# A change to a kernel

A Trainium2 kernel in raw Bass. Each change is traced through the code before it is run; then its result is given, and at the end why.

## The inputs

The reference program's inputs, by name, type and shape:

~~~text
L0_attn_x: float32 [8, 512, 128]
L0_attn_Wq: float32 [128, 128]
L0_attn_bq: float32 [128]
L0_attn_Wk: float32 [128, 128]
L0_attn_bk: float32 [128]
L0_attn_Wv: float32 [128, 128]
L0_attn_bv: float32 [128]
L0_attn_gamma: float32 [128]
L0_attn_beta: float32 [128]
L0_ffn_ln_scale: float32 [128]
L0_ffn_ln_bias: float32 [128]
L0_ffn_attn_w: float32 [128, 128]
L0_ffn_attn_b: float32 [128]
L0_ffn_gate_w: float32 [8, 128]
L0_ffn_w1: float32 [8, 128, 512]
L0_ffn_b1: float32 [8, 512]
L0_ffn_w2: float32 [8, 512, 128]
L0_ffn_b2: float32 [8, 128]
L0_ffn_next_w: float32 [128, 128]
L0_ffn_next_b: float32 [128]
~~~

## The kernel

This version passes the check below. Parts that the changes do not touch are left out, as marked.

~~~python
from contextlib import ExitStack
import concourse.bass as bass
from concourse import mybir
F32 = mybir.dt.float32
BF16 = mybir.dt.bfloat16
I32 = mybir.dt.int32
ALU = mybir.AluOpType
ACT = mybir.ActivationFunctionType
AX = mybir.AxisListType
P = 128
B, T, C = 8, 512, 128
HEADS, DH = 16, 8
E, HID = 8, 512
MB = 2
NT = B * T // P
TB = T // P
STEPS = B // MB
MT = NT // MB
LOADS = ((0, 2 * TB), (2 * TB, 2 * TB), (4 * TB, NT - 4 * TB))
GROUPS = ((0, 4 * TB), (4 * TB, 2 * TB), (6 * TB, 2 * TB))
FIRST = {t0 // TB: k for k, (t0, n) in enumerate(GROUPS)}
EC = T // 2
HC = HID // P
G = 4
NG = HEADS // G
PARTS = 3
VW = DH + 1
SPLIT = PARTS * PARTS * DH
MROW = SPLIT
LIVE = MROW + 1 + PARTS
BLOCK = 3
BAR_ROWS = 48
STACK = LIVE + BAR_ROWS
assert BAR_ROWS * BLOCK >= P and STACK <= P
QROWS = PARTS * DH + 1 + PARTS
BAR_KEYS = (0.0, 2.0 ** -37, 2.0 ** 13, 2.0 ** 63)
BAR_QUERIES = (-2.0 ** 62, -2.0 ** 12, -2.0 ** -38)
# ... lines 38 to 44 stand in the diff
TOP12 = -4096
class Tokens:
    def __init__(self, eng):
        self.eng, self.counts = eng, {}
    def next(self, sem, n=1):
        key = id(sem)
        count = self.counts.get(key, (sem, 0))[1] + n
        self.counts[key] = (sem, count)
        return count
    def settle(self):
        for sem, count in self.counts.values():
            self.eng.sem_inc(sem, -count)
        self.counts = {}
def rsqrt_newton(link, dve, y, t, a, steps):
    link(dve.tensor_scalar(t.bitcast(I32), a.bitcast(I32), 1, None, ALU.logical_shift_right))
    link(dve.tensor_scalar(y.bitcast(I32), t.bitcast(I32), -1, RSQRT_SEED, ALU.mult, ALU.add))
    for _ in range(steps):
        link(dve.tensor_tensor(t, y, y, ALU.mult))
        link(dve.tensor_tensor(t, t, a, ALU.mult))
        link(dve.tensor_scalar(t, t, -0.5, 1.5, ALU.mult, ALU.add))
        link(dve.tensor_tensor(y, y, t, ALU.mult))
def row_sum(link, dve, total, s16, s8, s4, s2, src):
    add = dve.tensor_tensor
    link(dve.tensor_reduce(s16, src.rearrange("p n (k l) -> p n l k", l=16), AX.X, ALU.add))
    v = s16.rearrange("p n (a b l) -> p n a b l", a=2, b=2)
    link(add(s8, v[:, :, :, 0, :], v[:, :, :, 1, :], ALU.add))
    link(add(s4, s8[:, :, 0, :], s8[:, :, 1, :], ALU.add))
    v = s4.rearrange("p n (a b) -> p n a b", b=2)
    link(add(s2, v[:, :, :, 0], v[:, :, :, 1], ALU.add))
# ... lines 74 to 77 left out
def build_program(nc, ctx, x, wq, wk, wv, wattn, wnext, w1, w2, cols, rows, out):
    def sb(name, shape, dt=F32, where=ctx):
        return where.enter_context(nc.sbuf_tensor(name, shape, dt))
    def sem(name):
        return ctx.enter_context(nc.semaphore(name))
    x_tiles = x.rearrange("b (n p) c -> p (b n) c", p=P)
    out_tiles = out.rearrange("b (n p) c -> p (b n) c", p=P)
    q_dram = nc.dram_tensor("q_scratch", (B, QROWS, HEADS, T), BF16, kind="Internal").ap()
    k_dram = nc.dram_tensor("k_scratch", (B, 2 * PARTS - 1, DH, HEADS, T), BF16, kind="Internal").ap()
    mask_dram = nc.dram_tensor("mask_scratch", (NT, P), BF16, kind="Internal").ap()
    x_all = sb("x_all", [P, NT, C])
    xn_all = sb("xn_all", [P, NT, C])
    gate_all = sb("gate_all", [P, NT, C])
    v_all = sb("v_all", [P, NT, HEADS * VW])
    zero_all = sb("zero_all", [P, NT])
    live_all = sb("live_all", [P, NT])
    ones_b = sb("ones_b", [PARTS, T], BF16)
    ident = sb("ident", [P, P])
    ident_b = sb("ident_b", [P, P], BF16)
    bar_q = sb("bar_q", [BAR_ROWS, T], BF16)
    bar_k = sb("bar_k", [BAR_ROWS, T], BF16)
    q_fixed = sb("q_fixed", [HEADS, 1 + PARTS, T], BF16)
    rows_sb = sb("rows_sb", [P, 4, C])
    half = sb("half", [P, 2, C])
    UNIT_DMAS = 16 * (2 * PARTS + 1)
    w1_room, w2_room = sb("w1_room", [P, E * HID]), sb("w2_room", [P, E * HC * C])
    assert NG * G * T == 2 * E * HID == 2 * E * HC * C
    w1_sb = w1_room[:, :].rearrange("p (e h) -> p e h", e=E)
    w2_sb = w2_room[:, :].rearrange("p (e j d) -> p e j d", e=E, j=HC)
    def stack_of(room):
        return room[:, :].bitcast(BF16).rearrange("p (g h t) -> p g h t", g=NG, h=G)
    q_own, k_own = sb("q_own", [P, E * HID]), sb("k_own", [P, E * HID])
# ... lines 110 to 116 stand in the diff
            n = QROWS if r == PARTS - 1 else PARTS * DH
            src = q_dram[bass.ds(b, 1), 0:n, G * g:G * g + G, :].rearrange("b r h t -> (b r) (h t)")
            sp.dma_start(qx[par][PARTS * DH * r:PARTS * DH * r + n, g].rearrange("p h t -> p (h t)"),
                         src).then_inc(stack_in[par][g], 16)
    def load_keys(sp, b, par, g):
        for r in range(PARTS):
            src = k_dram[bass.ds(b, 1), r:r + PARTS, :, G * g:G * g + G, :].rearrange("b p d h t -> (b p d) (h t)")
            sp.dma_start(kx[par][PARTS * DH * r:PARTS * DH * (r + 1), g].rearrange("p h t -> p (h t)"),
                         src).then_inc(stack_in[par][g], 16)
    def load_mask(sp, b, par, g, done):
# ... lines 127 to 138 stand in the diff
        def s1(name, shape, dt=F32):
            return sb(name, shape, dt, one)
        wq_sb, wk_sb, wv_sb = s1("wq_sb", [P, C]), s1("wk_sb", [P, C]), s1("wv_sb", [P, C])
        wattn_sb, wnext_sb = s1("wattn_sb", [P, C]), s1("wnext_sb", [P, C])
        cols_sb = s1("cols_sb", [P, cols.shape[1]])
        bq, bk, ln_scale, ln_bias, attn_b = (cols_sb[:, k:k + 1] for k in range(5))
        b2 = [cols_sb[:, 5 + e:6 + e] for e in range(E)]
        b1 = [[cols_sb[:, 5 + E + HC * e + j:6 + E + HC * e + j] for j in range(HC)] for e in range(E)]
        ones_p = s1("ones_p", [P, P], BF16)
        bias_rest = s1("bias_rest", [P, 2, C])
        bias_part = s1("bias_part", [P, PARTS, 2, C], BF16)
        bias_rows = s1("bias_rows", [P, 2, C], BF16)
        s16, s8, s4 = s1("s16", [P, NT, 16]), s1("s8", [P, NT, 2, 4]), s1("s4", [P, NT, 4])
        s2 = s1("s2", [P, NT, 2])
        win = s1("win", [P, NT, 4])
        small = s1("small", [P, 16, NT])
        cen, work = xn_all, gate_all
        quo = s1("quo", [P, TB, C])
        qhi = s1("qhi", [P, TB, C])
        qlo = s1("qlo", [P, TB, C])
        xl_st = s1("xl_st", [P, 2, TB, C])
        shift = s1("shift", [P, NT])
        xnT = s1("xnT", [P, 2, T])
        xlT = s1("xlT", [P, T])
        xaT = s1("xaT", [P, T])
        hid = s1("hid", [P, 2, HC, EC])
        eoT = s1("eoT", [P, T])
        full = s1("full", [P, 2, T])
        rest = s1("rest", [P, 2, T])
        mask_b = s1("mask_b", [P, NT], BF16)
        maskT = s1("maskT", [NT, P], BF16)
        parts = s1("parts", [P, 2, 2, PARTS, T], BF16)
        TRX, TRL, QB, KB, VB, XB, H0B = range(7)
        x_in = [sem(f"x_in{k}") for k in range(len(LOADS))]
# ... lines 173 to 194 left out
            "mask_ready", "maskT_done", "maskT_ready", "mask_out"))
        mean, var, a, v2, y, y2, t, t2, s, sh, sl, r, nr, rem, t3 = (small[:, k, :] for k in range(15))
        def store_parts(sp, i, o):
            for k in range((PARTS, 2 * PARTS - 1)[o]):
                part = k_dram[i:i + 1, k] if o == 1 else q_dram[i:i + 1, DH * k:DH * k + DH]
                dst = part.rearrange("b d h t -> (b h) d t")
                sp.dma_start(dst, parts[:, i % 2, o, k % PARTS, :]).then_inc(parts_out[i % 2][o], 16)
            if o == 0:
                sp.dma_start(q_dram[i, PARTS * DH:QROWS].rearrange("r h t -> h r t"),
                             q_fixed[:, :, :]).then_inc(parts_out[i % 2][0], 16)
        with nc.Block() as block:
            @block.sync
            def _(sp):
                for k, (t0, n) in enumerate(LOADS):
                    sp.dma_start(x_all[:, t0:t0 + n, :], x_tiles[:, t0:t0 + n, :]).then_inc(x_in[k], 16)
                    if k == 0:
                        sp.dma_start(rows_sb[:, :, :],
                                     rows.unsqueeze(0).broadcast_to([P, 4, C])).then_inc(rows_in, 16)
                    if k == 1:
                        for dst, src in ((wq_sb, wq), (wk_sb, wk), (wattn_sb, wattn), (wv_sb, wv), (wnext_sb, wnext)):
                            sp.dma_start(dst[:, :], src).then_inc(w_in, 16)
                        sp.dma_start(cols_sb[:, :], cols).then_inc(w_in, 16)
                sp.dma_start(w1_sb, w1.rearrange("e d h -> d e h")).then_inc(w_ffn_in, 16)
                sp.dma_start(w2_sb.rearrange("p e j d -> p (e j) d"),
                             w2.rearrange("e (j p) d -> p (e j) d", p=P)).then_inc(w_ffn_in, 16)
                tok = Tokens(sp)
                for i in range(B - 1):
                    sp.wait_ge(low_ready, tok.next(low_ready))
                    for o in range(2):
# ... lines 224 to 230 stand in the diff
            @block.gpsimd
            def _(pool):
                pool.memset(ident[:, :], 0.0).then_inc(blank, 1)
                pool.memset(ident_b[:, :], 0.0).then_inc(blank, 1)
                pool.memset(ones_p[:, :], 1.0).then_inc(blank, 1)
                pool.memset(ones_b[:, :], 1.0).then_inc(blank, 1)
                pool.memset(bias_rows[:, :, :], 0.0).then_inc(blank, 1)
                pool.memset(q_fixed[:, :, :], 0.0).then_inc(blank, 1)
                pool.wait_ge(blank, 6)
                pool.memset(q_fixed[:, 0, :], 1.0).then_inc(blank, 1)
                for unit in (ident, ident_b):
                    pool.affine_select(out=unit[:, :], in_=unit[:, :], compare_op=ALU.not_equal, fill=1.0, base=0,
                                       pattern=[[-1, P]], channel_multiplier=1).then_inc(blank, 1)
                pool.memset(v_all[:, :, :].rearrange("p n (h w) -> p n h w", w=VW)[:, :, :, DH], 1.0).then_inc(blank, 1)
                pool.wait_ge(blank, 10)
                pool.sem_inc(consts, 2)
                chain = [0]
                def link(ins):
                    chain[0] += 1
                    ins.then_inc(pool_self, 1)
                    pool.wait_ge(pool_self, chain[0])
                pool.wait_ge(rows_in, 16)
                both = rows_sb[:, 0:2, :]
                link(pool.tensor_copy(bias_part[:, 0], both))
                link(pool.tensor_tensor(bias_rest[:, :, :], both, bias_part[:, 0], ALU.subtract))
                link(pool.tensor_copy(bias_part[:, 1], bias_rest[:, :, :]))
                link(pool.tensor_tensor(bias_part[:, 2], bias_rest[:, :, :], bias_part[:, 1], ALU.subtract))
                for p in range(PARTS):
                    on_p = slice(32 * p, 32 * p + 1)
                    link(pool.tensor_copy(bias_rows[on_p, :, :], bias_part[on_p, p]))
                pool.sem_inc(bias_ready, 1)
                def below(bar, k, value, sign=1):
                    link(pool.affine_select(out=bar[:, 0:P], in_=bar[:, 0:P], compare_op=ALU.is_ge, fill=value,
                                            base=-k * sign, pattern=[[sign, P]], channel_multiplier=-BLOCK * sign))
                def bar_rows():
# ... lines 266 to 272 left out
                    for bar in (bar_k, bar_q):
                        ins = pool.tensor_copy(bar[:, P:T].rearrange("p (n t) -> p n t", t=P),
                                               bar[:, 0:P].unsqueeze(1).broadcast_to([BAR_ROWS, TB - 1, P]))
# ... lines 276 to 279 left out
                def second_roots(group):
                    at = slice(group[0], group[0] + group[1])
                    for _ in range(3):
# ... lines 283 to 286 left out
                    if group == GROUPS[0]:
# ... lines 288 to 294 left out
                def first_roots(tok, group):
                    at = slice(group[0], group[0] + group[1])
                    a_, y_, t_, u_, s_, sh_, sl_, rem_ = (v[:, at] for v in (a, y, t, t3, s, sh, sl, rem))
                    pool.wait_ge(seeds_ready, tok.next(seeds_ready))
                    for _ in range(3):
# ... lines 300 to 315 left out
                def root_halves(group):
                    at = slice(group[0], group[0] + group[1])
                    halves(s[:, at], sh[:, at], sl[:, at], t[:, at], t3[:, at])
                    pool.sem_inc(roots_ready, 1)
                def totals(tok, i):
                    at = slice(TB * i, TB * i + TB)
# ... lines 322 to 332 left out
                for i in range(B):
                    if i == 0:
                        pool.wait_ge(seeds_ready, tok.next(seeds_ready))
                    if i in FIRST:
                        second_roots(GROUPS[FIRST[i]])
                    totals(tok, i)
                    if i == 2:
                        root_halves(GROUPS[1])
                    if i == 5:
                        root_halves(GROUPS[2])
                    if i == 1:
                        first_roots(tok, GROUPS[1])
                    if i == 4:
                        first_roots(tok, GROUPS[2])
                pool.wait_ge(maskT_ready, 1)
                pool.dma_start(mask_dram, maskT[:, :]).then_inc(mask_out, 16)
                pool.wait_ge(mask_out, 16)
                for g in range(NG):
                    load_mask(pool, 0, 0, g, mask_in)
                pool.wait_ge(mask_in, 16 * NG)
                for g in range(NG):
                    pool.sem_inc(stack_in[0][g], 16)
                pool.sem_inc(blank, -10)
            @block.vector
            def _(dve):
                chain = [0]
                def link(ins):
                    chain[0] += 1
                    ins.then_inc(dve_self, 1)
                    dve.wait_ge(dve_self, chain[0])
                tt = dve.tensor_tensor
                def means(group):
                    at = slice(group[0], group[0] + group[1])
# ... lines 366 to 376 stand in the diff
                    link(tt(var[:, at], win[:, at, 0], win[:, at, 1], ALU.add))
                    link(tt(var[:, at], var[:, at], win[:, at, 2], ALU.add))
                    link(tt(var[:, at], var[:, at], win[:, at, 3], ALU.add))
                    link(dve.tensor_scalar(a[:, at], var[:, at], 1.0 / C, 1e-5, ALU.mult, ALU.add))
                    link(dve.tensor_scalar(v2[:, at], var[:, at], (1.0 + 1e-5) / C, 1e-5 * 1e-5, ALU.mult, ALU.add))
                def seeds(group):
                    at = slice(group[0], group[0] + group[1])
                    both, bits, first = small[:, 2:4, at], small[:, 6:8, at], small[:, 4:6, at]
                    link(dve.tensor_scalar(bits.bitcast(I32), both.bitcast(I32), 1, None, ALU.logical_shift_right))
                    link(dve.tensor_scalar(first.bitcast(I32), bits.bitcast(I32), -1, RSQRT_SEED, ALU.mult, ALU.add))
                    dve.sem_inc(seeds_ready, 1)
                def roots(group):
                    at = slice(group[0], group[0] + group[1])
                    a_, y_, t_, s_, sh_, sl_, r_, nr_, rem_ = (v[:, at] for v in (a, y, t, s, sh, sl, r, nr, rem))
                    seeds(group)
                    for _ in range(3):
                        link(tt(t_, y_, y_, ALU.mult))
                        link(tt(t_, t_, a_, ALU.mult))
                        link(dve.tensor_scalar(t_, t_, -0.5, 1.5, ALU.mult, ALU.add))
                        link(tt(y_, y_, t_, ALU.mult))
                    link(tt(s_, a_, y_, ALU.mult))
                    link(dve.tensor_scalar(sh_.bitcast(I32), s_.bitcast(I32), TOP12, None, ALU.bitwise_and))
                    link(tt(sl_, s_, sh_, ALU.subtract))
                    link(tt(t_, sh_, sh_, ALU.mult))
                    link(tt(rem_, a_, t_, ALU.subtract))
                    link(tt(t_, sh_, sl_, ALU.mult))
                    link(dve.scalar_tensor_tensor(out=rem_, in0=t_, scalar=-2.0, in1=rem_, op0=ALU.mult, op1=ALU.add))
                    link(tt(t_, sl_, sl_, ALU.mult))
                    link(tt(rem_, rem_, t_, ALU.subtract))
# ... lines 406 to 412 left out
                def inverses(tok, group):
                    at = slice(group[0], group[0] + group[1])
# ... lines 415 to 417 left out
                def quotients(i):
                    tiles = slice(TB * i, TB * i + TB)
                    cu, wu = cen[:, tiles, :], work[:, tiles, :]
                    link(tt(quo[:, :, :], cu, r[:, tiles].unsqueeze(2).broadcast_to([P, TB, C]), ALU.mult))
                    link(dve.tensor_scalar(qhi[:, :, :].bitcast(I32), quo[:, :, :].bitcast(I32), TOP12, None, ALU.bitwise_and))
                    link(tt(qlo[:, :, :], quo[:, :, :], qhi[:, :, :], ALU.subtract))
                    for in0, by, in1, op, dst in (
                            (qhi, sh, cu, ALU.subtract, wu), (qlo, sh, wu, ALU.add, wu),
                            (qhi, sl, wu, ALU.add, wu), (qlo, sl, wu, ALU.add, wu),
                            (wu, nr, quo, ALU.add, xn_all[:, tiles, :])):
                        for k in range(TB):
                            at = TB * i + k
                            ins = dve.scalar_tensor_tensor(out=dst[:, k, :], in0=in0[:, k, :], scalar=by[:, at:at + 1],
                                                           in1=in1[:, k, :], op0=ALU.mult, op1=op)
                        link(ins)
                    dve.sem_inc(xn_ready, 1)
                def sums(i):
                    tiles = slice(TB * i, TB * i + TB)
                    dve.tensor_reduce(s16[:, tiles, :], xn_all[:, tiles, :].rearrange("p n (k l) -> p n l k", l=16),
                                      AX.X, ALU.add).then_inc(lanes_ready, 1)
                def masks():
                    dve.wait_ge(sums_ready, B)
                    link(dve.tensor_scalar(zero_all[:, :], rem[:, :], 0.0, None, ALU.is_equal))
                    link(dve.tensor_scalar(live_all[:, :], zero_all[:, :], -1.0, 1.0, ALU.mult, ALU.add))
                    dve.tensor_scalar(mask_b[:, :], zero_all[:, :], -BIG, None, ALU.mult).then_inc(mask_ready, 1)
                def rests(tok, i):
                    dve.wait_ge(split_ready, tok.next(split_ready, 2))
                    tt(rest[:, :, :], full[:, :, :], parts[:, i % 2, :, 0, :], ALU.subtract).then_inc(rest_ready, 1)
                    dve.wait_ge(rest_ready, i + 1)
                def lows(tok, i):
                    dve.wait_ge(mid_ready, tok.next(mid_ready))
                    tt(parts[:, i % 2, :, 2, :], rest[:, :, :], parts[:, i % 2, :, 1, :],
                       ALU.subtract).then_inc(low_ready, 1)
# ... lines 451 to 464 stand in the diff
                    if i in FIRST and i > 0:
                        inverses(tok, GROUPS[FIRST[i]])
                    quotients(i)
# ... lines 468 to 480 stand in the diff
                lows(tok, B - 1)
                link(dve.memset(banks[:, OT, :], 0.0))
                dve.wait_ge(rows_in, 16)
                link(dve.tensor_scalar(half[:, :, :], rows_sb[:, 2:4, :], 0.5, None, ALU.mult))
            @block.scalar
            def _(act):
                act.wait_ge(w_in, 16 * 6)
                act.wait_ge(consts, 1)
                act.sem_inc(vb_free, 1)
                for s in range(2):
                    act.sem_inc(parts_out[s][0], 16 * STORES[0])
                    act.sem_inc(parts_out[s][1], 16 * STORES[1])
                def second_norm(tok, i):
                    act.wait_ge(sums_ready, tok.next(sums_ready))
                    for k in range(TB):
                        ins = act.activation(xl_st[:, i % 2, k, :], xn_all[:, TB * i + k, :], ACT.Identity,
                                             bias=shift[:, TB * i + k:TB * i + k + 1],
                                             scale=y2[:, TB * i + k:TB * i + k + 1])
                    ins.then_inc(xl_ready, 1)
                def norm_out(tok, n):
                    act.wait_ge(trx_done, tok.next(trx_done))
                    act.activation(xnT[:, n % 2, :], banks[:, TRX, :], ACT.Copy).then_inc(xnT_ready, 1)
                def second_out(tok):
                    act.wait_ge(trl_done, tok.next(trl_done))
                    act.activation(xlT[:, :], banks[:, TRL, :], ACT.Identity, bias=ln_bias,
                                   scale=ln_scale).then_inc(xlT_ready, 1)
                def product_out(tok):
                    act.wait_ge(xa_done, tok.next(xa_done))
                    act.activation(xaT[:, :], banks[:, XB, :], ACT.Identity, bias=attn_b).then_inc(xaT_ready, 1)
                def gelu_out(tok, i):
# ... lines 511 to 513 left out
                    if i < B - 1:
# ... lines 515 to 527 left out
                def values_out(tok, i):
                    act.wait_ge(v_done, tok.next(v_done))
                    at = slice(TB * i, TB * i + TB)
# ... lines 531 to 542 left out
                for i in range(B):
                    n, last = i % STEPS, i == B - 1
# ... lines 545 to 575 left out
            def _(pe):
# ... lines 577 to 605 left out
                def bias_first(row):
                    return mm(banks[:, VB, :], ones_p[:, :],
                              bias_rows[:, row:row + 1, :].broadcast_to([P, TB, C]), start=True, stop=False)
                def hold(n):
                    for _ in range(n):
                        mm(banks[:, TRX, :], ones_p[:, :], bias_rows[:, 0:1, :].broadcast_to([P, TB, C]),
# ... lines 612 to 628 left out
                for i in range(B):
# ... lines 630 to 632 left out
                    if i == B - 1:
# ... lines 634 to 655 left out
                    if i < B - 1:
                        hold(LATE_ROWS.get(i + 1, 0))
# ... lines 658 to 660 left out
                    if i < B - 1:
                        attn_product(tok, i + 1)
                hold(IDLE_PRODUCTS)
    with ExitStack() as two:
        def s2b(name, shape, dt=F32):
            return sb(name, shape, dt, two)
        SCHUNKS = ([(3, (h,)) for h in range(G)] + [(2, (h,)) for h in range(G)]
                   + [(1, (0, 1)), (1, (2, 3)), (0, tuple(range(G)))])
        KCHUNKS = ([((0, (h,)),) for h in range(G)] + [((2, (0, 1)),), ((2, (2, 3)),)]
                   + [((1, (h,)), (3, (h,))) for h in range(G)])
# ... lines 671 to 673 left out
        for c, parts_of in enumerate(KCHUNKS):
            at = c * T
            for k, heads in parts_of:
                for h in heads:
                    KPLACE[k, h] = at
                    at += T - P * k
            assert at == (c + 1) * T
        UNITS = B * NG
# ... lines 682 to 687 left out
        vg = s2b("vg", [P, NG, TB, G, VP])
        pt = s2b("pt", [P, NK * T])
        mx = s2b("mx", [P, 2, G, TB])
        mneg = s2b("mneg", [P, 2, G * TB])
        mparts = s2b("mparts", [P, 2, P], BF16)
        mT = s2b("mT", [PARTS * G * TB, 2, P], BF16)
        ots = s2b("ots", [P, T])
        rec = s2b("rec", [P, TB, G, 2])
# ... lines 696 to 706 left out
        s_done, s_free = sem("s_done"), sem("s_free")
        mparts_ready, mt_done, mT_ready = (sem(n) for n in ("mparts_ready", "mt_done", "mT_ready"))
        st_done, exp_done = sem("st_done"), sem("exp_done")
        early_free, late_free = sem("early_free"), sem("late_free")
        ot_done, ots_ready, otr_done = sem("ot_done"), sem("ots_ready"), sem("otr_done")
        dve_self, act_self, pool_self = sem("dve_self2"), sem("act_self2"), sem("pool_self2")
        stats_ready, res_free, out_ready, out_stored = (sem(n) for n in (
            "stats_ready", "res_free", "out_ready", "out_stored"))
        tanh_ready, gate_free = sem("tanh_ready"), sem("gate_free")
        factors_ready, half_out = sem("factors_ready"), sem("half_out")
        with nc.Block() as block:
            @block.sync
            def _(sp):
                def maxima(tok, par, g):
                    sp.wait_ge(mT_ready, tok.next(mT_ready))
                    sp.dma_start(qx[par][MROW + 1:LIVE, g].rearrange("p h (n t) -> p (h n) t", t=P),
                                 mT[:, g % 2, :]).then_inc(mrow_in[g % 2], 16)
                def load(b, par, g):
                    load_queries(sp, b, par, g)
                    load_keys(sp, b, par, g)
                    load_mask(sp, b, par, g, stack_in[par][g])
                def batch(tok, b):
                    par, last = b % 2, b == B - 1
                    if b == B - 3:
                        for s in range(2):
                            for o in range(2):
                                sp.wait_ge(parts_out[s][o], 16 * STORES[o] * (B // 2 + 1))
                    for g in range(NG):
                        if g < NG - 1:
                            maxima(tok, par, g + 1)
# ... lines 737 to 743 stand in the diff
                        store(tok, b - 1)
                        for k in range(0, TB, 2):
                            sp.wait_ge(half_out, k // 2 + 1)
                            sp.dma_start(out_tiles[:, b * TB + k:b * TB + k + 2, :],
                                         mixed[:, k:k + 2, :]).then_inc(out_stored, 16)
                        sp.wait_ge(out_stored, 16 * (B - 1) + 32)
                def store(tok, b):
                    sp.wait_ge(out_ready, tok.next(out_ready))
# ... lines 752 to 761 stand in the diff
            @block.gpsimd
            def _(pool):
                tt = pool.tensor_tensor
                chain = [0]
                def link(ins):
                    chain[0] += 1
                    ins.then_inc(pool_self, 1)
                    pool.wait_ge(pool_self, chain[0])
                def maxima(u):
                    pool.wait_ge(s_free, released(u))
                    part = [mparts[:, u % 2, G * TB * p:G * TB * (p + 1)] for p in range(PARTS)]
                    link(pool.tensor_scalar(mneg[:, 0], mx[:, u % 2].rearrange("p h n -> p (h n)"), -1.0, None, ALU.mult))
                    link(pool.tensor_copy(part[0], mneg[:, 0]))
                    link(tt(mneg[:, 1], mneg[:, 0], part[0], ALU.subtract))
                    link(pool.tensor_copy(part[1], mneg[:, 1]))
                    tt(part[2], mneg[:, 1], part[1], ALU.subtract).then_inc(mparts_ready, 1)
                def values_in(b, g):
                    pool.tensor_copy(vg[:, g, :, :, VW * (g % 2):VW * (g % 2 + 1)],
                                     v_all[:, b * TB:b * TB + TB, G * VW * g:G * VW * (g + 1)].rearrange(
                                         "p n (h w) -> p n h w", w=VW))
                def normalise(tok):
                    var, y = seed[:, 0], seed[:, 1]
                    pool.wait_ge(stats_ready, tok.next(stats_ready))
                    for _ in range(3):
                        link(tt(newton[:, :], y, y, ALU.mult))
                        link(tt(newton[:, :], newton[:, :], var, ALU.mult))
                        link(pool.tensor_scalar(newton[:, :], newton[:, :], -0.5, 1.5, ALU.mult, ALU.add))
                        link(tt(y, y, newton[:, :], ALU.mult))
                    link(tt(mix[:, 0], res[:, :, :], aggr[:, :, 0:1].broadcast_to([P, TB, C]), ALU.subtract))
                    link(tt(mix[:, 1], mix[:, 0], y.unsqueeze(2).broadcast_to([P, TB, C]), ALU.mult))
# ... lines 792 to 797 left out
                def scaled():
                    link(tt(mix[:, 0], mix[:, 1], half[:, 0:1, :].broadcast_to([P, TB, C]), ALU.mult))
                    link(tt(mix[:, 1], mix[:, 0], half[:, 1:2, :].broadcast_to([P, TB, C]), ALU.add))
# ... lines 801 to 807 left out
                def last_factors(tok, b):
                    at = bass.ds(b * TB, TB)
                    link(tt(mix[:, 1], gate[:, :, :], half[:, 1:2, :].broadcast_to([P, TB, C]), ALU.mult))
                    link(tt(mix[:, 1], mix[:, 1], x_all[:, at, :], ALU.add))
                    link(tt(mix[:, 0], gate[:, :, :], half[:, 0:1, :].broadcast_to([P, TB, C]), ALU.mult))
                    pool.wait_ge(out_stored, 16 * b)
                    pool.sem_inc(factors_ready, 1)
                def batch(tok, b):
                    first, last = b == 0, b == B - 1
                    for g in range(NG):
                        if not (last and g >= NG - 2):
                            maxima(NG * b + g + 2)
                        if g == 0 and not first:
                            values_in(b, NG - 1)
                        if g > 0 and not last:
                            values_in(b + 1, g - 1)
                        if g == 0 and not first:
                            gate_in(tok, b - 1)
                        if g == 1 and not first:
                            normalise(tok)
                        if g == 2 and not first:
                            scaled()
                        if g == 3 and not first:
# ... lines 831 to 835 left out
                for g in range(NG):
# ... lines 837 to 841 left out
                for b in range(B):
                    batch(tok, b)
            @block.vector
            def _(dve):
# ... lines 846 to 860 left out
                def attended(tok, pair):
                    dve.wait_ge(otr_done, tok.next(otr_done))
                    v = banks[:, S0 + slots[0] % SLOTS, :].rearrange("p (n j w) -> p n j w", n=TB, j=G)[
                        :, :, :, 0:VP].rearrange("p n j (u w) -> p n j u w", u=2)
                    link(dve.reciprocal(rec[:, :, :, :], v[:, :, :, :, DH]))
                    for u in range(2):
                        at = G * DH * (2 * pair + u)
                        ins = tt(att[:, :, at:at + G * DH].rearrange("p n (j d) -> p n j d", d=DH), v[:, :, :, u, 0:DH],
                                 rec[:, :, :, u].unsqueeze(3).broadcast_to([P, TB, G, DH]), ALU.mult)
                    ins.then_inc(s_free, 1)
                    slots[0] += 1
                def last_rows():
# ... lines 873 to 875 left out
                    for k in range(0, TB, 2):
                        two = slice(k, k + 2)
# ... lines 878 to 905 left out
                def batch(tok, b):
                    first, last = b == 0, b == B - 1
                    for g in range(NG):
                        for c in range(NS):
                            if not (last and g >= NG - 2):
# ... lines 911 to 913 left out
                            if c == 6 and g == 0 and not first:
                                attended(tok, 1)
                            if not first:
# ... lines 917 to 931 left out
                for b in range(B):
                    batch(tok, b)
            @block.scalar
            def _(act):
# ... lines 936 to 939 left out
                def maxima(tok, u):
                    act.wait_ge(mt_done, tok.next(mt_done))
                    act.activation(mT[:, u % 2, :], banks[:, bank(), :].bitcast(BF16)[0:PARTS * G * TB, 0:P],
# ... lines 943 to 952 left out
                def batch(tok, b):
                    first, last = b == 0, b == B - 1
                    for g in range(NG):
                        for j in range(NK):
                            if j == 0 and not (first and g == 0):
# ... lines 958 to 961 left out
                            act.activation(pt[:, T * j:T * j + T], banks[:, bank(), :],
                                           ACT.Exp, scale=SCALE).then_inc(exp_done, 1)
                            if j == 3 and g % 2 == 0 and not (first and g == 0):
                                output(tok)
                            if j == 3 and not (last and g == NG - 1):
                                maxima(tok, g + 1)
                            if (g, j) == (0, 7) and not first:
# ... lines 969 to 977 left out
                for b in range(B):
                    batch(tok, b)
            @block.tensor
            def _(pe):
# ... lines 982 to 991 left out
                def chunk(tok, par, u, c):
                    q, heads = SCHUNKS[c]
                    g, w = u % NG, P * (q + 1)
                    by = par if u < NG else 1 - par
                    bank = slot(tok)
                    for i, h in enumerate(heads):
                        o = banks[:, bank, w * i:w * i + w]
                        if q > 0:
                            mm(o[:, 0:w - P], qx[by][0:LIVE, g, h, P * q:P * q + P], kx[by][0:LIVE, g, h, 0:w - P],
                               start=True, stop=True)
                        ins = mm(o[:, w - P:w], qx[by][0:STACK, g, h, P * q:P * q + P],
                                 kx[by][0:STACK, g, h, w - P:w], start=True, stop=True)
# ... lines 1004 to 1008 left out
                def keys(tok, par, g, j):
                    bank, at = place(tok), 0
                    for k, heads in KCHUNKS[j]:
                        n = T - P * k
                        for h in heads:
                            o = banks[:, bank, at:at + n]
                            if k < TB - 1:
                                mm(o[:, P:n], kx[par][0:LIVE, g, h, P * k:P * k + P],
                                   qx[par][0:LIVE, g, h, P * k + P:T], start=True, stop=True)
                            ins = mm(o[:, 0:P], kx[par][0:STACK, g, h, P * k:P * k + P],
                                     qx[par][0:STACK, g, h, P * k:P * k + P], start=True, stop=True)
                            at += n
                    ins.then_inc(st_done, 1)
                def values(u, part):
                    g = u % NG
                    blocks, behind = part
                    pe.wait_ge(exp_done, shown(u, behind - 1))
                    for k in blocks:
                        n = T - P * k
                        for h in range(G):
                            ins = mm(banks[32 * h:32 * h + VP, OT, P * k:T], vg[:, g, k, h, :],
                                     pt[:, KPLACE[k, h]:KPLACE[k, h] + n], start=(k == 0 and g % 2 == 0),
                                     stop=(k == TB - 1 and g % 2 == 1), skip_group_check=True)
                    ins.then_inc(early_free if part is EARLY else late_free if g % 2 == 0 else ot_done, 1)
                def outputs(tok):
                    bank = slot(tok)
                    pe.wait_ge(ots_ready, tok.next(ots_ready))
                    for k in range(TB):
                        ins = pe.transpose(banks[:, bank, P * k:P * k + P], ots[:, P * k:P * k + P], ident[:, :])
                    ins.then_inc(otr_done, 1)
                def batch(tok, b):
                    par, first, last = b % 2, b == 0, b == B - 1
                    for g in range(NG):
                        u = NG * b + g
# ... lines 1043 to 1050 stand in the diff
                        keys(tok, par, g, 0)
                        keys(tok, par, g, 1)
                        if ahead:
                            chunk(tok, par, g + 2, 1)
                        keys(tok, par, g, 2)
                        if ahead:
                            chunk(tok, par, g + 2, 2)
                        keys(tok, par, g, 3)
                        if ahead:
                            chunk(tok, par, g + 2, 3)
                        if u > 0:
                            values(u - 1, LATE)
                        if ahead:
                            chunk(tok, par, g + 2, 4)
                        if u + 1 < UNITS:
                            maxima(tok, g + 1)
                        keys(tok, par, g, 4)
                        if ahead:
                            chunk(tok, par, g + 2, 5)
                        keys(tok, par, g, 5)
                        if ahead:
                            chunk(tok, par, g + 2, 6)
                        if g % 2 == 0 and u > 0:
                            outputs(tok)
                        keys(tok, par, g, 6)
                        if ahead:
                            chunk(tok, par, g + 2, 7)
                            chunk(tok, par, g + 2, 8)
                        keys(tok, par, g, 7)
                        if ahead:
                            chunk(tok, par, g + 2, 9)
                        keys(tok, par, g, 8)
                        values(u, EARLY)
                        keys(tok, par, g, 9)
                        if ahead:
                            chunk(tok, par, g + 2, 10)
# ... lines 1087 to 1095 stand in the diff
                        mm(banks[:, ST0 + RING - 1, :], qx[0][0:LIVE, u, 0, 0:P], kx[0][0:LIVE, u, 0, :],
                           start=True, stop=True)
                        if (u, c) == (1, 5):
                            maxima(tok, 0)
                for b in range(B):
                    batch(tok, b)
_COLS = ["L0_attn_bq", "L0_attn_bk", "L0_ffn_ln_scale", "L0_ffn_ln_bias", "L0_ffn_attn_b"]
_ROWS = ["L0_attn_bv", "L0_ffn_next_b", "L0_attn_gamma", "L0_attn_beta"]
def kernel(**inputs):
    import numpy as np
    import concourse.bacc as bacc
    from concourse.bass_utils import run_bass_kernel_spmd
    a = {k: np.asarray(v) for k, v in inputs.items()}
    b1 = a["L0_ffn_b1"].reshape(E * HC, P)
    arrays = {
        "x": a["L0_attn_x"],
        "wq": a["L0_attn_Wq"], "wk": a["L0_attn_Wk"], "wv": a["L0_attn_Wv"],
        "wattn": a["L0_ffn_attn_w"].T, "wnext": a["L0_ffn_next_w"].T,
        "w1": a["L0_ffn_w1"], "w2": a["L0_ffn_w2"],
        "cols": np.concatenate([np.stack([a[k] for k in _COLS]), a["L0_ffn_b2"], b1]).T,
        "rows": np.stack([a[k] for k in _ROWS]),
    }
    nc = bacc.Bacc("TRN2", target_bir_lowering=False, num_devices=1)
    maps, args = {}, []
    for name, v in arrays.items():
        v = np.ascontiguousarray(v)
        maps[f"in_{name}_dram"] = v
        args.append(nc.dram_tensor(f"in_{name}_dram", v.shape, mybir.dt.from_np(v.dtype), kind="ExternalInput").ap())
    args.append(nc.dram_tensor("out_0_dram", (B, T, C), F32, kind="ExternalOutput").ap())
# ... lines 1125 to 1127 left out
~~~

## The check

Each version is built for the chip and then run in the instruction-level simulator with its race detector on. The run must end, and the outputs must be finite and agree with the reference within bounds. A version can fail by a data race, a semaphore race, a deadlock, NaN or inf, wrong values, a read of memory that it has not written, or a refusal by the build. The simulator fills memory that was never written with NaN and refuses most reads of bytes that still belong to an earlier tile.

## Change 1, to the kernel above

~~~diff
--- before.py
+++ after.py
@@ -38,7 +38,7 @@
 STORES = (PARTS + 1, 2 * PARTS - 1)
 BIG = 2.0 ** 100
 HELD = 22
-LATE_ROWS = {2: 6, 5: 8}
+LATE_ROWS = {2: 6}
 IDLE_PRODUCTS = 8
 SCALE = float(DH) ** -0.5
 RSQRT_SEED = 0x5F3759DF
@@ -110,7 +110,7 @@
     qx, kx = [stack_of(q_own), stack_of(w1_room)], [stack_of(k_own), stack_of(w2_room)]
     stack_in = [[sem(f"stack_in{par}_{g}") for g in range(NG)] for par in range(2)]
     mask_in = sem("first_mask_in")
-    fixed_in = [sem("fixed_in_even"), sem("fixed_in_odd")]
+    fixed_in = [[sem(f"fixed_in{par}_{g}") for g in range(NG)] for par in range(2)]
     banks = ctx.enter_context(nc.psum_tensor("banks", [P, 8, 512], F32))
     def load_queries(sp, b, par, g):
         for r in range(PARTS):
@@ -127,12 +127,12 @@
         src = mask_dram[bass.ds(b * TB, TB), :].rearrange("n t -> (n t)")
         sp.dma_start(kx[par][MROW:MROW + 1, g],
                      src.unsqueeze(0).unsqueeze(0).broadcast_to([1, G, T])).then_inc(done, 16)
-    def load_fixed(sp, par):
-        sp.dma_start(kx[par][MROW + 1:LIVE].rearrange("p g h t -> p (g h) t"),
-                     ones_b[:, :].unsqueeze(1).broadcast_to([PARTS, HEADS, T])).then_inc(fixed_in[par], 16)
+    def load_fixed(sp, par, g):
+        sp.dma_start(kx[par][MROW + 1:LIVE, g],
+                     ones_b[:, :].unsqueeze(1).broadcast_to([PARTS, G, T])).then_inc(fixed_in[par][g], 16)
         for stack, bar in ((kx[par], bar_k), (qx[par], bar_q)):
-            sp.dma_start(stack[LIVE:STACK].rearrange("p g h t -> p (g h) t"),
-                         bar[:, :].unsqueeze(1).broadcast_to([BAR_ROWS, HEADS, T])).then_inc(fixed_in[par], 16)
+            sp.dma_start(stack[LIVE:STACK, g],
+                         bar[:, :].unsqueeze(1).broadcast_to([BAR_ROWS, G, T])).then_inc(fixed_in[par][g], 16)
     SLOTS, RING = 4, 3
     S0, ST0, OT = 0, SLOTS, SLOTS + RING
     with ExitStack() as one:
@@ -224,7 +224,8 @@
                         store_parts(sp, i, o)
                     if i == 1:
                         sp.wait_ge(bars_ready, 1)
-                        load_fixed(sp, 0)
+                        for g in range(NG):
+                            load_fixed(sp, 0, g)
                     if 2 <= i < 2 + NG:
                         load_queries(sp, 0, 0, i - 2)
                         load_keys(sp, 0, 0, i - 2)
@@ -366,11 +367,13 @@
                     xg = x_all[:, at, :]
                     row_sum(link, dve, mean[:, at], s16[:, at, :], s8[:, at, :, :], s4[:, at, :], s2[:, at, :], xg)
                     link(dve.tensor_scalar(mean[:, at], mean[:, at], 1.0 / C, None, ALU.mult))
-                def variances(group):
+                def centred(group):
                     t0, n = group
                     at = slice(t0, t0 + n)
                     xg = x_all[:, at, :]
                     link(tt(cen[:, at, :], xg, mean[:, at].unsqueeze(2).broadcast_to([P, n, C]), ALU.subtract))
+                def variances(group):
+                    at = slice(group[0], group[0] + group[1])
                     link(tt(work[:, at, :], cen[:, at, :], cen[:, at, :], ALU.mult))
                     link(dve.tensor_reduce(win[:, at, :], work[:, at, :].rearrange("p n (w k) -> p n w k", k=32),
                                            AX.X, ALU.add))
@@ -451,14 +454,17 @@
                     dve.wait_ge(low_ready, i + 1)
                 def statistics(group):
                     means(group)
+                    centred(group)
                     variances(group)
                     seeds(group)
                 tok = Tokens(dve)
                 dve.wait_ge(x_in[0], 16)
                 means(LOADS[0])
+                centred(LOADS[0])
                 variances(LOADS[0])
                 dve.wait_ge(x_in[1], 16)
                 means(LOADS[1])
+                centred(LOADS[1])
                 variances(LOADS[1])
                 roots(GROUPS[0])
                 for i in range(B):
@@ -468,13 +474,17 @@
                     sums(i)
                     if i > 1:
                         lows(tok, i - 2)
+                    if i == 3:
+                        means(GROUPS[2])
+                        centred(GROUPS[2])
+                    if i == 4:
+                        variances(GROUPS[2])
+                        seeds(GROUPS[2])
                     if i > 0:
                         rests(tok, i - 1)
                     if i == 1:
                         dve.wait_ge(x_in[2], 16)
                         statistics(GROUPS[1])
-                    if i == 4:
-                        statistics(GROUPS[2])
                 masks()
                 lows(tok, B - 2)
                 rests(tok, B - 1)
@@ -737,7 +747,11 @@
                         elif not last:
                             maxima(tok, 1 - par, 0)
                         if not last:
+                            if b == 0:
+                                load_fixed(sp, 1, g)
                             load(b + 1, 1 - par, g)
+                            if (b, g) == (0, 1):
+                                store_parts(sp, B - 1, 1)
                         if g == 0 and b >= 2:
                             store(tok, b - 2)
                     if last:
@@ -752,10 +766,8 @@
                     sp.dma_start(out_tiles[:, bass.ds(b * TB, TB), :], mixed[:, :, :]).then_inc(out_stored, 16)
                 tok = Tokens(sp)
                 sp.wait_ge(low_ready, B)
-                for o in range(2):
-                    store_parts(sp, B - 1, o)
                 sp.wait_ge(w2_done, B)
-                load_fixed(sp, 1)
+                store_parts(sp, B - 1, 0)
                 maxima(tok, 0, 0)
                 for b in range(B):
                     batch(tok, b)
@@ -1043,8 +1055,8 @@
                         ahead = u + 2 < UNITS
                         pe.wait_ge(mrow_in[g % 2], tok.next(mrow_in[g % 2], 16))
                         if ahead:
-                            if first and g == 2:
-                                pe.wait_ge(fixed_in[1], 48)
+                            if first:
+                                pe.wait_ge(fixed_in[(g + 2) // NG][(g + 2) % NG], 48)
                             loaded = stack_in[par if g + 2 < NG else 1 - par][(g + 2) % NG]
                             pe.wait_ge(loaded, tok.next(loaded, UNIT_DMAS))
                             chunk(tok, par, g + 2, 0)
@@ -1087,9 +1099,9 @@
                     if last:
                         values(UNITS - 1, LATE)
                         outputs(tok)
-                pe.wait_ge(fixed_in[0], 48)
                 tok = Tokens(pe)
                 for u in range(2):
+                    pe.wait_ge(fixed_in[0][u], 48)
                     pe.wait_ge(stack_in[0][u], tok.next(stack_in[0][u], UNIT_DMAS))
                     for c in range(NS):
                         chunk(tok, 0, u, c)
~~~

### Trace

1. The hunks, in order.
 - `LATE_ROWS` loses key 5, so `hold` gets fewer products.
 - `fixed_in` becomes 2 × 4 semaphores, `fixed_in[par][g]`.
 - `load_fixed(sp, par, g)` now writes one head group: `kx[par][73:76, g]`, `kx[par][76:124, g]` and `qx[par][76:124, g]`, adding 48 to `fixed_in[par][g]`.
 - Phase one, SP at `i == 1`: four calls `load_fixed(sp, 0, g)`.
 - DVE: `variances` is split into `centred` and `variances`; for GROUPS[2], means and centring move to `i == 3`, the rest to `i == 4`.
 - Phase two, SP: at `b == 0`, `load_fixed(sp, 1, g)` stands before each `load(1, 1, g)`; `store_parts(sp, B - 1, 1)` moves to (0, 1); the prologue keeps only `store_parts(sp, B - 1, 0)`.
 - PE: the waits on `fixed_in` change in `batch` and in the prologue.

2. `hold(LATE_ROWS.get(i + 1, 0))`: at i = 4 this is now `hold(0)`, and `for _ in range(n)` issues nothing. The visible part of `hold` only writes `banks[:, TRX, :]` as filler. The hidden rest of that call is not needed for zero trips. Closed.

3. Are the new DMA shapes legal? MROW = 72, LIVE = 76, STACK = 124. `kx[par][73:76, g]` is [3, 4, 512], and its source `ones_b` broadcast is [3, 4, 512]. The bars are [48, 4, 512] on both sides. Partition is dim 0, and the broadcast is on the source, which the Trainium skill allows on its DMA page. All are BF16, so no cast is asked of SP. Legal. Six more semaphores are added to the visible set.

4. DVE split. Does `means(GROUPS[2])` at i = 3 read tiles that have arrived? GROUPS[2] is tiles 24 to 31; LOADS[2] covers 16 to 31, and `dve.wait_ge(x_in[2], 16)` stands at i = 1. It has.
 `centred` writes `cen` (`xn_all`) tiles 24 to 31, whose next DVE users after `variances` are `quotients(6)` and `quotients(7)`. `variances` at i = 4 reads `cen` after `link` has waited on its write. `s16` tiles 24 to 31 are used by `sums` only at i = 6 and 7. Between i = 3 and i = 4 DVE writes `xn_all` tiles 16 to 19 only.

5. `seeds_ready` after the split: `roots(GROUPS[0])` gives 1, `statistics(GROUPS[1])` at i = 1 gives 2, `seeds(GROUPS[2])` at i = 4 gives 3. The Pool waits at i = 0, at i = 1 through `first_roots`, and at i = 4. For its third wait Pool first needs `totals` 0 to 4, which rest on `sums(0..4)`; DVE does `sums(4)` before `seeds(GROUPS[2])`. DVE's `inverses` for GROUPS[2] comes at i = 6, after the seeds. No cycle appears in the printed lines.

6. The late `store_parts(sp, B - 1, 1)` reads `parts[:, 1, 1, ...]`, allocated in `one`, while tensors of `two` may occupy that region. `parts` is the last listed tensor of `one`. Bytes before it, per partition: weights and columns about 2752, constants and bias 3328, sums, `win` and `small` 6400, `quo`/`qhi`/`qlo` 6144, `xl_st` 4096, `shift` 128, `xnT`/`xlT`/`xaT` 8192, `hid` 8192, `eoT` 2048, `full` and `rest` 8192, the masks 320; about 49.8 KB. The half for odd i starts 6 KB further.
 The printed tensors of `two`, `vg` to `rec`, take about 28 KB if VP = 18. The hidden lines 696 to 706 add `res`, `att`, `gate`, `mix`, `mixed` and small ones, so the sum cannot be completed. `mix` has two [4, 128] F32 halves (4 KB) and the others are about 2 KB each, which would leave it below 49.8 KB. No overlap is shown.

7. Are the stored keys of batch 7 read too early? `k_dram[7]` is read by `load(7, 1, g)` at b = 6. SP at `b == B - 3` = 5 waits `parts_out[s][o]` for `16 * STORES[o] * 5`: one initial grant plus four stores per parity. The store at (0, 1) is issued before that wait, so it can be met, and it covers the late store. Closed.

8. Writes of `load_fixed(sp, 1, g)` against phase one: `kx[1]` and `qx[1]` are `w2_room` and `w1_room`, read by the FFN products. `sp.wait_ge(w2_done, B)` still stands before the batches. Closed for the old readers.

9. New readers of parity 0. Prologue u = 0, 1 waits `fixed_in[0][0]` and `[0][1]`. In `batch` at b = 0, g = 0 the index is (2 // 4, 2) = [0][2]; g = 1 gives [0][3]. These precede `chunk`, which reads `qx[by][0:STACK, g]` and `kx[by][0:STACK, g]`. Complete.

10. New readers of parity 1. At b = 0, g = 2 the wait is `fixed_in[1][0]`; at g = 3 it is `fixed_in[1][1]`. SP issues these at b = 0, g = 0 and g = 1, after `maxima(tok, 0, 1)` and `maxima(tok, 0, 2)`. Those need `mT_ready` for units 1 and 2, whose PE maxima come in units 0 and 1. No deadlock.

11. Who waits for `fixed_in[1][2]` and `[1][3]`? The wait is under `if first:`, and `first` is `b == 0`. At b = 1, g = 0, unit 4 reads ahead to unit 6: `chunk(tok, 1, 2, ...)`, with `by = par` = 1. Its waits in `batch` here are `mrow_in[0]` and `stack_in[1][2]`, then mm reads `kx[1][0:STACK, 2, ...]`, rows 76 to 123 included, and all of `[0:LIVE]`. At b = 1, g = 1 group 3 is the same. The old `pe.wait_ge(fixed_in[1], 48)` covered all four groups at once; that is gone.

12. Could `stack_in[1][2]` carry the order? It counts `UNIT_DMAS` = 16 × 7: three query, three key and one mask DMA. The three fixed DMAs increment only `fixed_in`. They were issued earlier on the same SP queue, but the Trainium skill's DMA page says completion is not FIFO per issuing engine.
 By its rule for k, the bar DMA with 48 partitions uses 16 engines. The loads have 24 rows (k = 12), 28 rows (k = 14) and a mask with slowest dim 4 (k = 4). Engines 14 and 15 thus carry part of the bars and no load at all; the sequencer grants the remaining increments at once. A full `stack_in` says nothing about them.

13. Could another wait close it? SP's `maxima` waits `mT_ready`, the stores add to `parts_out`, and no printed SP line waits on `fixed_in`. The later waits on `mrow_in` count only the maxima DMAs. The left-out PE lines 982 to 991 and 1004 to 1008 lie around helpers shared by all units; the diff itself renames every printed wait on `fixed_in`, and none for [1][2] or [1][3] is among them.

14. Weighing. The DVE split, the late key store and the new shapes hold up. The ordering hole for groups 2 and 3 of parity 1 exists on every schedule: DMA writes into SBUF rows 73 to 75 and 76 to 123, matmul reads of the same bytes, and no semaphore between. In time the writes probably land long before unit 6 is read, so values would likely be right; a race detector is expected to report the unordered pair. The remaining doubt is a detector that treats one queue's DMAs as ordered. The forecast is a data race.

Verdict before the run: it fails with a data race (chance of passing: 13 in 100).

### Result

The version failed with a data race.

~~~text
RaceCondition: Single-core race (core 0)
READ(w2_room) without proper synchronization with prior op WRITE(w2_room) that updates fixed_in1_2 to 32, but this READ only waited on fixed_in1_2 >= 0. The prior op is SDMA packets on HWDGE queue of SP (qSPDynamicHW) engines 0,1,2,3,4,5,6,7,8,9,10,11,12,13,14,15 (#144 on engine 0).
Prior Instruction I-1909 :  SP DMACopy out=[dt.bfloat16@w2_room_set+626688:[[8192, 48], [512, 4], [1, 512]]] in=[dt.bfloat16@bar_k_set:[[512, 48], [0, 4], [1, 512]]] queue=qSPDynamicHW mode=Copy oob_is_err=True cce_op=AluOpType.bypass single_packet=False ant_dge_precooked=False  update:S[fixed_in1_2]+=16
Current Instruction I-5251 :  PE Matmult out=[dt.float32@banks_set+1920:[[4096, 128], [1, 128]]] in=[dt.bfloat16@w2_room_set+4480:[[8192, 124], [1, 128]], dt.bfloat16@w1_room_set+4480:[[8192, 124], [1, 128]]] start_tensor_calc=True stop_tensor_calc=True tile_size=(128, 128) tile_position=(0, 0)  update:S[s_done]++1
~~~

## Trying a fix

Step 11 found this. The read at offset 4480 is `kx[1][0:STACK, 2, 0, 384:512]`, unit 6; the write at 626688 = 76 × 8192 + 4096 is the `bar_k` copy, bringing `fixed_in1_2` to 32. Units 6 and 7 each need their group's 48.

~~~diff
--- before.py
+++ after.py
@@ -1056,6 +1056,6 @@
                         pe.wait_ge(mrow_in[g % 2], tok.next(mrow_in[g % 2], 16))
                         if ahead:
-                            if first:
-                                pe.wait_ge(fixed_in[(g + 2) // NG][(g + 2) % NG], 48)
+                            if u + 2 < 2 * NG:
+                                pe.wait_ge(fixed_in[(u + 2) // NG][(u + 2) % NG], 48)
                             loaded = stack_in[par if g + 2 < NG else 1 - par][(g + 2) % NG]
                             pe.wait_ge(loaded, tok.next(loaded, UNIT_DMAS))
~~~

The test now admits u = 0 to 5, so units 2 to 7 wait for 48 on their own semaphore; units 0 and 1 keep the prologue waits. All eight groups are covered before their first `chunk`. SP issues each fixed copy before the load that PE awaits anyway, so no cycle arises. The remaining risk is a second fault behind this one, such as the late key store reading `parts` over a tensor on left-out lines. Chance of passing: 88 in 100.

The patched version passed the check.

The run confirms the repair: with the wait reaching units 6 and 7 the check passes (the patched version was not run on a chip). The patch cures the fault by supplying the missing waits for the two remaining groups, and gives up no part of the change. The late key store, the other risk named in the forecast, met no fault in the simulator. The same line mends group 3, which no message named; no other printed place needs mending.

## Why change 1 failed

The rule is the Trainium skill's DMA page: completion is not FIFO per issuing engine, and a later DMA's full count says nothing about SDMA engines which that DMA did not use. Before the change the prologue's `pe.wait_ge(fixed_in[0], 48)` and the one wait on `fixed_in[1]` at b = 0, g = 2 each covered all four groups of a parity.

The chip lacks the order too, for the bar rows that engines 14 and 15 carry; stale rows there are possible but were not observed on one, and the long gap makes them unlikely.

The trace in hindsight. Step 11 decided it, by asking who waits on `[1][2]` and `[1][3]`; step 12 rightly denied `stack_in` that role. The result settles step 14's doubt: one SP queue does not order the pair for the detector.

Step 14 claimed too much for rows 73 to 75. By that page's rules the three-row `ones_b` DMA runs on engines 0 to 2, which the later loads also use, and a semaphore increment lands only after the earlier writes of its engine, so a full `stack_in` does cover those rows. This agrees with the message: I-5251 is the second matmul of its chunk, and the first, which reads `[0:LIVE]`, was not reported. The same rule orders the bar DMAs' shares on engines 0 to 13, which the 28-row query load also uses, so step 14 claimed too much there too. The race lies in the shares of rows 76 to 123 that engines 14 and 15 carry; the message lists all engines of the DMA and does not single these out.

Step 6 rested on left-out tensors and an assumed VP; the patched version keeps the late key store and passes, so no detected overlap follows in the simulator. Step 13 leaned on left-out PE lines, and the message's `>= 0` removes that doubt for `fixed_in1_2`. Group 3 had the same hole in the code, though the message names only group 2.

To carry over. When one DMA semaphore is split per group, list every group's first reader and its wait, including readers that run ahead into the next batch; a guard on the first batch can leave later groups uncovered. A full count on a later DMA's semaphore from the same SP or ACT queue does not stand in for it where that DMA does not use all the engines that carry the bytes in question.
